# A change to a kernel

A Trainium2 kernel in raw Bass. Each change is traced through the code before it is run; then its result is given, and at the end why.

## The inputs

The reference program's inputs, by name, type and shape:

~~~text
x: float32 [2, 2048, 512]
ctx_1024: float32 [2, 77, 512]
L0_attn_Wz: float32 [4, 512, 128]
L0_attn_bz: float32 [4, 128]
L0_attn_Wh: float32 [4, 512, 128]
L0_attn_bh: float32 [4, 128]
L0_attn_Wg: float32 [512, 512]
L0_attn_bg: float32 [512]
L0_xattn_Wq: float32 [512, 512]
L0_xattn_bq: float32 [512]
L0_xattn_Wk: float32 [512, 512]
L0_xattn_bk: float32 [512]
L0_xattn_Wv: float32 [512, 512]
L0_xattn_bv: float32 [512]
L0_xattn_Wo: float32 [512, 512]
L0_xattn_bo: float32 [512]
L0_ffn_gate_W: float32 [512, 4]
L0_ffn_gate_b: float32 [4]
L0_ffn_W1: float32 [4, 512, 512]
L0_ffn_b1: float32 [4, 512]
L0_ffn_g1: float32 [4, 512]
L0_ffn_be1: float32 [4, 512]
L0_ffn_W2: float32 [4, 512, 512]
L0_ffn_b2: float32 [4, 512]
L0_ffn_g2: float32 [4, 512]
L0_ffn_be2: float32 [4, 512]
~~~

## The kernel

This version passes the check below. Parts that the changes do not touch are left out, as marked.

~~~python
from contextlib import ExitStack
import numpy as np
import concourse.bass as bass
from concourse import mybir
F32, F32R, I32 = mybir.dt.float32, mybir.dt.float32r, mybir.dt.int32
ACT = mybir.ActivationFunctionType
ALU = mybir.AluOpType
AX = mybir.AxisListType
P = 128
B, S, D = 2, 2048, 512
T = B * S
KC = D // P
CH = 512
TPC = CH // P
NCH = T // CH
NT = T // P
CPB = S // CH
NH, DH = 16, 32
HPG = P // DH
SK = 77
GK = HPG * SK
NE = 4
EPS = 1e-5
MASKED = 2.0 ** 99
# ... lines 25 to 31 stand in the diff
EARLY = 2 * EARLY_CH * TPC - (NE - 1)
PLANNED = max(EARLY, NSLOT - EARLY)
FRONT = 18
HI, LO = 0, 1
SQ = 32
ROUTE_CHOSEN, ROUTE_COUNTED, ROUTE_SHIFTED, ROUTE_WEIGHED, NROUTE = 7, 11, 13, 21, 28
TERMS = ((HI, HI), (HI, LO), (LO, HI))
ROW_BZ, ROW_BH, ROW_BG, ROW_BQ, ROW_BK, ROW_G1, ROW_BE1 = 0, 4, 8, 12, 16, 20, 36
NROWS = 52
TABW = NE * REG // P
def need(engine, semaphore, value):
    if isinstance(value, int) and value <= 0:
        return
    engine.wait_ge(semaphore, value)
def need_alone(engine, semaphore, value, passed):
    need(engine, semaphore, value)
    engine.sem_inc(passed, 1)
def decoder_layer(nc, io, out, scratch_kind="Internal"):
    ctx = ExitStack()
    with ctx:
        def sb(name, shape, dt):
            return ctx.enter_context(nc.sbuf_tensor(name, shape, dt))
        def sem(name):
            return ctx.enter_context(nc.semaphore(name))
        def sems(names):
            return [sem(n) for n in names.split()]
        def dram(name, shape, dt):
            return nc.dram_tensor(name, shape, dt, kind=scratch_kind).ap()
        x1_d = dram("x1_rows", [T, D], F32)
        xf_d = dram("xf_rows", [T + P, D], F32)
        slots_d = dram("slot_table", [NE * REG, 2], I32)
        v_d = dram("value_rows", [B, SK, D], F32)
        ws_d = dram("expert_parts", [2 * NE, 2, KC, P, D], F32)
        x_v = io["x"].rearrange("b (c j p) f -> (b c) p j f", j=TPC, p=P)
        x1_v = x1_d.rearrange("(c j p) f -> c p j f", j=TPC, p=P)
        xf_v = xf_d[0:T, :].rearrange("(n p) f -> n p f", p=P)
        xf_quarters = xf_d.rearrange("t (q f) -> (t q) f", q=KC)
        xf_sq = xf_d[0:T, :].rearrange("(c b r) f -> c r b f", b=CH // SQ, r=SQ)
        out_v = out[0:T, :].rearrange("(n p) f -> n p f", p=P)
        KB_ = 256
        R = sb("operands", [P, 136 * KB_], F32R)
        r_base = nc.sbuf_base - 136 * 1024
        F = sb("rows", [P, 64 * KB_], F32)
        def r_at(kb, n):
            return R[:, int(kb * KB_):int(kb * KB_) + n]
        def f_at(kb, n):
            return F[:, int(kb * KB_):int(kb * KB_) + n]
        def w_at(kb):
            return r_at(kb, 2 * KC * D).rearrange("p (a k f) -> p a k f", a=2, k=KC)
        wz, wk, wh, wg, wv = (w_at(kb) for kb in (0, 16, 32, 99.25, 115.25))
        wq, wo = wk, wv
        kblk = r_at(48, 2 * B * KC * GK).rearrange("p (a b m g) -> p a b m g", a=2, b=B, m=KC)
        xnT = w_at(67.25)
        hTr = w_at(83.25)
        w_stage = r_at(131.25, 2 * D).rearrange("p (a f) -> p a f", a=2)
        zeros_r = r_at(131.25, 4 * KB_)
        ctxT = r_at(83.25, 2 * KC * B * SK).rearrange("p (a k n) -> p a k n", a=2, k=KC)
        kT = r_at(91.25, 2 * B * KC * SK).rearrange("p (a b m s) -> p a b m s", a=2, b=B, m=KC)
        ring = f_at(0, 3 * TPC * D).rearrange("p (r j f) -> p r j f", r=3, j=TPC)
        xn = f_at(24, TPC * D).rearrange("p (j f) -> p j f", j=TPC)
        za = f_at(32, 2 * CH).rearrange("p (i t) -> p i t", i=2)
        zb = f_at(36, CH)
        w_late = f_at(38, D)
        hT = f_at(40, KC * CH).rearrange("p (m t) -> p m t", m=KC)
        gate = f_at(48, 2 * CH).rearrange("p (i t) -> p i t", i=2)
        ghT = f_at(52, KC * CH).rearrange("p (m t) -> p m t", m=KC)
        w_raw = f_at(60, 2 * D).rearrange("p (i f) -> p i f", i=2)
        raw_wk, raw_wv, raw_wz, raw_wh, raw_wg = (f_at(kb, KC * D).rearrange("p (k f) -> p k f", k=KC)
                                                  for kb in (32, 40, 16, 8, 48))
        ctx_rows = f_at(24, B * D).rearrange("p (b f) -> p b f", b=B)
        v_rows = f_at(56, B * D).rearrange("p (b f) -> p b f", b=B)
        bv_rows = f_at(60, D)
        prow = f_at(63.25, P)[0:NROWS]
        tab0 = f_at(62, TABW * 2).bitcast(I32).rearrange("p (n w) -> p n w", w=2)
        x1T, qT, outT = (w_at(kb) for kb in (0, 32, 99.25))
        last_hi = [r_at(kb, 2 * CH).rearrange("p (m t) -> p m t", m=2) for kb in (48, 57.625)]
        last_lo = [r_at(kb, 2 * CH).rearrange("p (m t) -> p m t", m=2) for kb in (131.25, 4)]
        A = nc.alloc_sbuf_tensor_at("whole_operands", [P, 21 * KB_], F32, offset=r_base + 72 * 1024 + 256)
        pT = A[:, 0:16 * KB_].rearrange("p (i h t) -> p i h t", i=2, h=HPG)
        v_keys = A[:, 16 * KB_:20 * KB_].rearrange("p (b f) -> p b f", b=B)
        wide_gate_p, wide_gate = (half_kb.rearrange("p (k e) -> p k e", k=KC)
                                  for half_kb in (A[:, 20 * KB_:20 * KB_ + P], f_at(58, P)))
        turned_early, turned_late = (half_kb.rearrange("p (b e) -> p b e", b=TPC)
                                     for half_kb in (A[:, 20 * KB_ + P:21 * KB_], f_at(58.5, P)))
        mask_r = r_at(67.25, GK)
        ident_r = r_at(96.25, P)
# ... lines 118 to 139 left out
        before = sb("before", [P, P], F32)
# ... lines 141 to 325 left out
        def tiles_of(engine, tile, known=()):
# ... lines 327 to 335 left out
            for i in range(FRONT):
                tile(i // 2, i % 2, lambda count=5: by_tile(i, count), NSLOT - 1 - i)
            engine.wait_ge(plan_ready, 2)
            with engine.Fori(FRONT // 2, (NSLOT - 5) // 2) as n:
# ... lines 340 to 347 left out
        def in_squares(n, u):
            return u == 0 and (not isinstance(n, int) or n >= SQUARES_N)
        def gathers(n, u):
            return 16 * (P // SQ * n - (P // SQ - 1) * SQUARES_N) if in_squares(n, u) else 16 * n
        def slot_loads(n, u):
            return 16 * ((KC + 1) * n - KC * SQUARES_N) if in_squares(n, u) else 16 * n
# ... lines 354 to 356 left out
        def _(sp):
# ... lines 358 to 514 left out
            def load_slots(n, u):
# ... lines 516 to 520 left out
                if in_squares(n, u):
# ... lines 522 to 587 left out
        def _(pe):
# ... lines 589 to 898 left out
                probs_to_keys(c, 3, 0)
                early_experts.append(expert_at(pe, 2))
                pe.wait_ge(s_read, TPC * HPG * KC * NCH)
                rows_in(0, 0)
                probs_to_keys(c, 3, 1)
                xf_to_features(c - 1, c, 2)
                attend(c, 3)
                xf_to_features(c - 1, c, 3)
                pe.wait_ge(experts_ready, 1)
                prime(m1_bank[0])
                rows_in(0, 1)
                gate_scores(c)
            pe.wait_ge(consts_done, 1)
            pe.wait_ge(late_lo, NCH)
            pe.wait_ge(z_ready, KC * NCH)
            queries(0, -1, 0)
            pe.wait_ge(features_read, rows_read(-1, 3))
            for j in range(2):
                gated_back(NCH - 1, j)
            pe.wait_ge(b_ready, KC * NCH)
            pe.wait_ge(gate_ready, KC * NCH)
            pe.wait_ge(mask_ready, 2)
            pe.wait_ge(k_placed, 16 * 2 * HPG)
            queries(0, -1, 1)
            scores(0, 0, (0, 1))
            scores(0, 0, (2, 3))
            for j in range(2, TPC):
                gated_back(NCH - 1, j)
            queries(0, -1, 2)
            scores(0, 1, (0, 1))
            queries(0, -1, 3)
            scores(0, 1, (2, 3))
            pe.wait_ge(a_t_read, A_T_GROUPS)
            pe.wait_ge(v_in, 16)
            first_turn()
            b_turn(1, back2=False)
            for c in range(2, EARLY_CH + 1):
                b_turn(c)
            b_turn(EARLY_CH + 1, totals=True)
            for c in range(EARLY_CH + 2, NCH - 1):
                b_turn(c)
            def expert_product(dst, e, w, stationary, terms=range(len(TERMS))):
                for t in terms:
                    a, a2 = TERMS[t]
                    for k in range(KC):
                        last = nc.tensor.matmul(
                            dst, stationary[:, a, k, :],
                            weights[:, w, bass.ds(e, 1), a2, k, :].rearrange("p e f -> p (e f)"),
                            start=False, stop=(t == len(TERMS) - 1 and k == KC - 1), skip_group_check=True)
                return last
            def rows_in(n, u):
                i = 2 * n + u
                pe.wait_ge(gathered[u], 16 * (n + 1))
                need(pe, cx_lo, i - 1)
                for k in range(KC):
                    last = nc.tensor.transpose(cx_bank[u][:, k * P:(k + 1) * P],
                                               xg[u].rearrange("p (f k) -> p k f", k=KC)[:, k], ident[:, :])
                last.then_inc(cx_done[u], 1)
            def first_product(i, u, e):
                pe.wait_ge(experts_ready, 2 * e + 1)
                pe.wait_ge(m1_filled, i + 1)
                pe.wait_ge(cx_hi, i + 1)
                expert_product(m1_bank[u], e, 0, xT, (0, 1))
                pe.wait_ge(cx_lo, i + 1)
                expert_product(m1_bank[u], e, 0, xT, (2,)).then_inc(m1_done, 1)
            def hidden_in(i, u):
                pe.wait_ge(n1_ready, i + 1)
                need(pe, hl_ready, i)
                for k in range(KC):
                    last = nc.tensor.transpose(ch_bank[:, k * P:(k + 1) * P], n1[u][:, k * P:(k + 1) * P], ident[:, :])
                last.then_inc(ch_done, 1)
            def second_product(i, u, e, between=None):
                pe.wait_ge(experts_ready, 2 * e + 2)
                pe.wait_ge(m2_filled, i + 1)
                pe.wait_ge(hh_ready, i + 1)
                expert_product(m2_bank[u], e, 1, hTc, (0, 1))
                pe.wait_ge(hl_ready, i + 1)
                if between is not None:
                    hidden_in(*between)
                expert_product(m2_bank[u], e, 1, hTc, (2,)).then_inc(m2_done, 1)
# ... lines 979 to 988 stand in the diff
                if early == 0:
                    pe.wait_ge(features_read, rows_read(tail, 3))
                    prime(m2_bank[0])
                    gate_products(tail_bank, tail).then_inc(tail_gate_done, 1)
                if early == 1:
                    pe.wait_ge(tail_pos_read, 1)
                    prime(m2_bank[1])
# ... lines 996 to 1002 stand in the diff
                    position_products(tail_bank, True).then_inc(tail_pos_done, 1)
            last, tail = NCH - 1, NCH
            early_experts = []
            last_turn(last, early_experts)
            for j in range(TPC):
                project(last, tail, j)
            positions(last - 1, tail, "r")
            first_product(0, 0, early_experts[0])
            for j in range(2):
                xf_to_features(last, tail, j)
            pe.wait_ge(mm_read, mm_num(tail, "o3") + 1)
            prime(m1_bank[1])
            first_product(1, 1, early_experts[1])
            for j in range(2, TPC):
                xf_to_features(last, tail, j)
            rows_in(1, 0)
            pe.wait_ge(mm_read, mm_num(tail, "r") + 1)
            tiles_of(pe, c_tile, early_experts)
        @block.scalar
        def _(act):
            def hi_part(dst, src, scale=1.0):
                return nc.scalar.activation(dst, src, ACT.Copy, scale=scale)
            act.dma_start(ctx_rows[0:SK], io["ctx_1024"].rearrange("b s f -> s b f")).then_inc(ctx_in, 16)
            act.dma_start(raw_wk, io["L0_xattn_Wk"].rearrange("(k p) f -> p k f", p=P)).then_inc(wk_in, 16)
            act.wait_ge(const_ready, 1)
            nc.scalar.activation(warm, ident[:, 0:1], ACT.Sigmoid)
            def weight_hi(w, raw, loaded, count):
                act.wait_ge(loaded, count)
                hi_part(w[:, HI], raw).then_inc(w_hi, 1)
            def x_hi(c, ks=range(KC)):
                for k in ks:
                    act.wait_ge(a_t_done, t_group(c) + k + 1)
                    hi_part(xnT[:, HI, k, :], t_bank[k % 2]).then_inc(xnT_hi, 1)
            for half_k in range(2):
                act.wait_ge(ctxT_done, half_k + 1)
                hi_part(ctxT[:, HI, 2 * half_k:2 * half_k + 2, :],
                        t_bank[half_k][:, 0:2 * B * SK].rearrange("p (k n) -> p k n", k=2)).then_inc(ctxT_hi, 1)
            weight_hi(wk, raw_wk, wk_in, 16)
            weight_hi(wv, raw_wv, wv_in, 32)
            weight_hi(wz, raw_wz, wz_in, 64)
            x_hi(0, (0, 1))
            weight_hi(wh, raw_wh, wh_in, 64)
            act.wait_ge(pcol_ready, 1)
            for m in range(KC):
                act.wait_ge(k_done, m + 1)
                nc.scalar.activation(kT[:, HI, :, m, :], k_bank[m][:, 0:B * SK].rearrange("p (b s) -> p b s", b=B),
                                     ACT.Identity, bias=pcol[:, ROW_BK + m:ROW_BK + m + 1]).then_inc(k_hi, 1)
            x_hi(0, (2, 3))
            weight_hi(wg, raw_wg, wg_in, 16)
            def h_hi(c, m):
                act.wait_ge(h_ready, 4 * c + m + 1)
                hi_part(hTr[:, HI, m, :], hT[:, m, :]).then_inc(hT_hi, 1)
            def split_piece_hi(c, n):
                act.wait_ge(split_in[n % 2], 16 * (2 * c + n // 2 + 1))
                need(act, split_out, 16 * (4 * c + n))
                hi_part(w_stage[:, HI], w_raw[:, n % 2]).then_inc(split_hi, 1)
            def x1_hi(c, ks):
                for k in ks:
                    act.wait_ge(b_t_done, t_num(c - 1, f"x{k}") + 1)
                    hi_part(x1T[:, HI, k, :], tb(c - 1, f"x{k}")).then_inc(x1T_hi, 1)
            def late_part(w, a, c, first):
                k = c if first else c - KC
                return w[:, a, k, :] if isinstance(c, int) else w[:, a, bass.ds(k, 1), :].rearrange("p k f -> p (k f)")
            def late_weight_hi(c, first):
                act.wait_ge(late_in, 16 * (c + 1))
                hi_part(late_part(wo if first else wq, HI, c, first), w_late, 1.0 if first else Q_SCALE).then_inc(late_hi, 1)
            def a_chunk(c, early, first=False, last=False):
                for m in range(KC):
                    n = 4 * c + m
                    if m:
                        h_hi(c, m - 1)
                    act.wait_ge(z_done, n + 1)
                    need(act, h_ready, n - 1)
                    nc.scalar.activation(za[:, m % 2, :], z_bank[m % 2], ACT.Sigmoid,
                                         bias=pcol[:, ROW_BZ + m:ROW_BZ + m + 1]).then_inc(z_ready, 1)
                    if first and m == 2:
                        act.wait_ge(zero_out, 32)
                    if last and m == 2:
                        late_weight_hi(c, early)
                    if m == (2 if first else 1) or m == 3:
# ... lines 1083 to 1277 left out
            def rows_hi(n, u):
                act.wait_ge(cx_done[u], n + 1)
                need(act, m1_done, 2 * n + u)
                if in_squares(n, u):
# ... lines 1282 to 1298 left out
            def hidden(i, e, after=None, behind=False):
                if after == 1:
# ... lines 1301 to 1307 left out
                if after is not None and after >= 2 and not behind:
# ... lines 1309 to 1312 left out
                if after is not None and after >= 2 and behind:
                    deviations(i, True, True)
                if after is not None and after < 2:
# ... lines 1316 to 1326 left out
            def c_tile(n, u, coming, after):
                i = 2 * n + u
                early = i if isinstance(i, int) else FRONT
                experts = coming()
                if after >= 2:
                    fill_first(i + 2, u, experts[4])
                if early < 2:
                    hidden(i, experts[2])
                    act.wait_ge(primed, 3 + early)
                fill_second(i, u, experts[2])
                if early >= 2:
                    hidden(i, experts[2], after, in_squares(n + 1 + u, 1 - u))
# ... lines 1339 to 1341 left out
                if early >= 1:
                    weighed_be2(*((n, 0) if u else (n - 1, 1)), experts[1])
                if after >= 1:
                    hidden_norm(i + 1, 1 - u)
                if after >= 3:
# ... lines 1347 to 1370 left out
        def _(dve):
# ... lines 1372 to 1732 left out
            def first_tiles(experts):
                for e in experts:
# ... lines 1735 to 1756 left out
            def plan_experts(at, count, part):
                experts, rows = tile_e[:, 0:count], tile_row[:, 0:count]
                if part == 0:
                    plan_step(V.tensor_tensor(experts, tile_ge[:, 0, 0:count], tile_ge[:, 1, 0:count], ALU.add))
                    plan_step(V.tensor_tensor(experts, experts, tile_ge[:, 2, 0:count], ALU.add))
                else:
                    plan_step(V.tensor_copy(plan_e[:, at:at + count], experts))
# ... lines 1764 to 2009 left out
            def rows_lo(n, u):
                dve.wait_ge(cx_hi, 2 * n + u + 1)
                if in_squares(n, u):
# ... lines 2013 to 2036 left out
            def gather_rows(n, u):
                need(dve, gathered[u], gathers(n, u))
                dve.wait_ge(slots_in[u], slot_loads(n + 1, u))
                if in_squares(n, u):
# ... lines 2041 to 2071 left out
            def c_tile(n, u, coming, after):
                i = 2 * n + u
                last = (n, 0) if u else (n - 1, 1)
                early = i if isinstance(i, int) else FRONT
# ... lines 2076 to 2079 left out
                if after >= 3 and in_squares(n + 1 + u, 1 - u):
# ... lines 2081 to 2085 left out
                if after == 1:
                    inverse(i, True, False)
                    norm_shift(i + 1)
                if early < ROOTS_FROM:
                    add_eps(i, after >= 2, early >= 1)
                if after >= 5:
# ... lines 2092 to 2094 left out
                if early >= ROOTS_FROM:
                    inverse(i + (after < 2), after >= 2, True)
                if after >= 2:
# ... lines 2098 to 2109 left out
                if after >= 2:
                    statistics(i + 2, 0, m1_bank[u], m1_done, c1_stat)
                    moments(i + 2, 0, c1_stat, c1_aggr)
                if after >= 3:
# ... lines 2114 to 2179 left out
        def _(pool):
# ... lines 2181 to 2283 left out
            def gather(n, u, parts=range(P // SQ)):
# ... lines 2285 to 2289 left out
                if in_squares(n, u):
# ... lines 2291 to 2325 left out
            def c_tile(n, u, coming, after):
                i = 2 * n + u
                early = i if isinstance(i, int) else FRONT
# ... lines 2329 to 2332 left out
                if u == 0 and after >= 4 and in_squares(n + 2, 0):
                    gather(n + 2, 0, (2, 3))
                if after >= 5 and in_squares(n + 2 + u, 1 - u):
                    gather(n + 2 + u, 1 - u, (0, 1))
                elif after >= 5:
# ... lines 2338 to 2370 left out
~~~

## The check

Each version is built for the chip and then run in the instruction-level simulator with its race detector on. The run must end, and the outputs must be finite and agree with the reference within bounds. A version can fail by a data race, a semaphore race, a deadlock, NaN or inf, wrong values, a read of memory that it has not written, or a refusal by the build. The simulator fills memory that was never written with NaN and refuses most reads of bytes that still belong to an earlier tile.

## Change 1, to the kernel above

~~~diff
--- before.py
+++ after.py
@@ -25,7 +25,7 @@
 Q_SCALE = -float(DH) ** -0.5
 NSLOT = 2 * T // P + NE - 1
 ROOTS_FROM = 2
-SQUARES_FROM = 14
+SQUARES_FROM = 18
 SQUARES_N = SQUARES_FROM // 2
 REG = (T // P + NE + 2) * P
 EARLY_CH = NCH - 4
@@ -979,10 +979,12 @@
             def prime(bank):
                 nc.tensor.matmul(bank, weights[:, 0, 0, HI, 0, 0:P], weights[:, 0, 0, HI, 0, :], start=True,
                                  stop=True).then_inc(primed, 1)
+            def hidden_before(n, u):
+                return u == 1 and in_squares(n + 2, 0)
             def c_tile(n, u, coming, after):
                 i = 2 * n + u
                 early = i if isinstance(i, int) else FRONT
-                if after >= 2:
+                if after >= 2 and not hidden_before(n, u):
                     hidden_in(i, u)
                 if after >= 3 and not in_squares(n + 1 + u, 1 - u):
                     rows_in(n + 1 + u, 1 - u)
@@ -996,7 +998,8 @@
                 experts = coming()
                 if after >= 2:
                     first_product(i + 2, u, experts[4])
-                second_product(i, u, experts[2], (i + 1, 1 - u) if 1 <= after < 3 else None)
+                second_product(i, u, experts[2],
+                               (i + 1, 1 - u) if 1 <= after < 3 or hidden_before(n + u, 1 - u) else None)
                 if early == 0:
                     pe.wait_ge(tail_gate_read, 1)
                     pe.wait_ge(route, NROUTE * last + ROUTE_COUNTED)
~~~

### Trace

1. The diff, hunk by hunk.
- Hunk 1: `SQUARES_FROM` goes from 14 to 18, so `SQUARES_N` goes from 7 to 9. It feeds `in_squares`, `gathers` and `slot_loads` (semaphores `gathered[0]`, `slots_in[0]`) on all five engines.
- Hunk 2: new predicate `hidden_before(n, u)` = `u == 1 and in_squares(n + 2, 0)`. PE skips `hidden_in(i, u)` at the head of such a tile. It touches `ch_bank`, `n1[u]`, `n1_ready`, `hl_ready`, `ch_done`.
- Hunk 3: `second_product` gets `between = (i + 1, 1 - u)` when `hidden_before(n + u, 1 - u)` holds.

2. Constants. T = 4096, NSLOT = 64 + 3 = 67. FRONT = 18, so tiles 0 to 17 (n = 0 to 8) are unrolled with `after` = 66 - i. The loop runs n = 9 to 30, tiles 18 to 61. Tiles 62 to 66 follow in lines that are left out.

3. Is `in_squares` consistent for a register n? It returns true for every non-integer n with u = 0. Printed calls in the loop use n, n + 1 or n + 2, smallest 9, and 9 >= `SQUARES_N` = 9. Both forms agree, with no margin. A call with n - 1 would break this. `last = (n - 1, 1)` carries u = 1, where the predicate is false for any n.

4. Do the counts still join? `gathers(9, 0)` = 16 * (36 - 27) = 144 = 16 * 9, nine plain gathers. `gathers(10, 0)` = 16 * 13, four more parts. `slot_loads(9, 0)` = 16 * (45 - 36) = 144, and `slot_loads(10, 0)` = 224, five more loads. PE `rows_in(n, 0)` now also runs for n = 7, 8 and waits for `gathered[0]` >= 128, 144, the plain counts. Its guard `not in_squares(n + 1 + u, 1 - u)` matches the guards on DVE and Pool. The bodies of `gather`, `load_slots`, `rows_hi` and `rows_lo` are left out.

5. Is each `hidden_in` issued once? For an even tile (n, 0), hunk 3 tests `hidden_before(n, 1)`, the same expression that the odd tile (n, 1) tests for its skip. It first holds at n + 2 >= 9, n = 7. Tile 14 issues `hidden_in(15, 1)` inside its second product and tile 15 skips. For an odd tile, `hidden_before(n + 1, 0)` is false, so even tiles keep their head call. In the loop, n = 20: head `hidden_in(40, 0)`, then `hidden_in(41, 1)` between, and tile 41 skips.

6. The tail. Tile 62 (after 4): head call for 62, between for 63; tile 63 skips. Tile 64 (after 2): head call, between for 65. Tile 65 (after 1): no head call, between for 66. Tile 66 has after 0, u = 0, n = 33: `hidden_before(33, 1)` = `in_squares(35, 0)`, true for an integer and for a register. The new condition parses as `(1 <= after < 3) or hidden_before(...)`, and the second term has no test on `after`. In the passing version tile 66 received `None`; now it receives `(67, 1)`.

7. What does `hidden_in(67, 1)` wait for? `pe.wait_ge(n1_ready, i + 1)` asks for 68. The tiles are 0 to 66, and `n1_ready` is counted one per tile, so it ends at 67. The printed producer on ScalarE is `if after >= 1: hidden_norm(i + 1, 1 - u)`: tile 65 normalises tile 66, and tile 66 with after 0 issues none. The body of `hidden_norm` and the tail call are left out. The guards `early >= 1`, `after == 1` and `if after >= 1` only have meaning if `c_tile` also runs with after 0, and the front passes `NSLOT - 1 - i`, which gives 0 at i = 66. PE therefore stops before the last `expert_product(m2_bank[u], e, 1, hTc, (2,))`, and `m2_done` never reaches 67.

8. The moved call in the steady state. Tile 14 on PE: `first_product(16)`, two terms of the second product, wait `hl_ready` >= 15, then `n1_ready` >= 16. ScalarE issues `hidden_norm(15, 1)` in its tile 14, after `weighed_be2(6, 1)` for tile 13, whose product is finished. No printed wait there needs `m2_done` of tile 14. The lines between are left out, so a cycle at tile 14 is not shown. The overwrite of `ch_bank` follows `need(pe, hl_ready, 15)`, the same wait as at the old place. That wait guards the bank.

9. Is `hTc` overwritten early? `ch_done` for tile 15 now fires before the third term of tile 14, which reads `hTc[:, LO]`. The writers of `hTc` and their waits are left out. The passing version already issues this order at tiles 64 and 65, which suggests a wait on `m2_done` but does not show it. A race here stays possible and unproven.

10. Weighing. The counts of hunk 1 join and the pairing holds for tiles 14 to 65. The race of step 9 is possible and would be met earlier, but no printed line shows it. The wait at tile 66 for `n1_ready` >= 68 cannot be met on any schedule, so it ranks first. The expected result is that PE blocks in the last tile, the readers of `m2_done` block behind it, and the run ends in a deadlock.

Verdict before the run: it deadlocks (chance of passing: 5 in 100).

### Result

The version deadlocked.

~~~text
DeadlockException: Deadlock detected!
simulate(): machine quiescent with 5 timeline(s) still parked — deadlock:
  The program has branches, so an instruction said to be still to come may never run.
  Core 0: PE is stuck at I-8890 (EventSemaphore, just before kernel.py:968): n1_ready (Sem221) is 67 and must be >= 68. Everything found on this core that adds to it has run; ACT I-12581 (Activation, kernel.py:1328) is the last in program order.
  Core 0: PL is stuck at I-18030 (EventSemaphore, just before kernel.py:2321): y2_ready (Sem225) is 66 and must be >= 67. DVE I-17134 (TensorScalarPtr, kernel.py:2074) would add 1, but comes 12 instructions after I-17109, where DVE is stuck.
  Core 0: DVE is stuck at I-17109 (EventSemaphore, just before kernel.py:2023): m2_done (Sem213) is 66 and must be >= 67. PE I-8898 (Matmult, kernel.py:944) would add 1, but comes 8 instructions after I-8890, where PE is stuck.
  Core 0: ACT is stuck at I-12702 (EventSemaphore, just before kernel.py:1301): c2_aggr (Sem217) is 66 and must be >= 67. DVE I-17113 (BNStatsAggregate, kernel.py:2026) would add 1, but comes 3 instructions after I-17109, where DVE is stuck.
  Core 0: SP is stuck at I-1309 (EventSemaphore, just after kernel.py:523): added0 (Sem246) is 528 and must be >= 544. PL I-18033 (DMACopy, kernel.py:2321) would add 16, but comes 2 instructions after I-18030, where PL is stuck.
~~~

## Trying a fix

Step 7 found this fault: PE's `n1_ready` is 67 and must be >= 68 because hunk 3 hands tile 66 `(67, 1)`. The other four parked engines follow from it. The repair must tie both alternatives of that condition to `after >= 1`; the skip in `c_tile` already has `after >= 2`.

~~~diff
--- before.py
+++ after.py
@@ -1000,5 +1000,5 @@
                     first_product(i + 2, u, experts[4])
                 second_product(i, u, experts[2],
-                               (i + 1, 1 - u) if 1 <= after < 3 or hidden_before(n + u, 1 - u) else None)
+                               (i + 1, 1 - u) if after >= 1 and (after < 3 or hidden_before(n + u, 1 - u)) else None)
                 if early == 0:
                     pe.wait_ge(tail_gate_read, 1)
~~~

Tile 66 again gets `None`, so PE issues its last product and `m2_done` can reach 67, which frees the other four engines. Tiles 14 to 65 keep the change: each `hidden_in` is still issued once, including 65 and 66. The patch moves no count. What remains is a fault the deadlock hid, such as the early `ch_done` of step 9 or wrong values; the run reached the last tile, so this weighs little. Chance of passing: 88 in 100.

The patched version passed the check.

The run confirms the cure: with the last tile excluded, the check ends without a deadlock, and no fault showed behind it (not run on a chip). The patch gives up nothing of the change: `SQUARES_FROM` stays 18, and the moved `hidden_in` stays for the odd tiles 15 to 63. The head condition already tests `after >= 2` and needs no mending. No hunk of the change was tested alone, so none is proven by itself.

## Why change 1 failed

A wait for more than the sum of all increments never passes; here the producer, ScalarE, guards `hidden_norm(i + 1, 1 - u)` with `if after >= 1`, and the message shows `n1_ready` at 67 after everything found that adds to it had run. Before the change, the lower bound of `1 <= after < 3` kept PE to the same tiles. A chip would hang too: the Trainium skill, "Debugging Trainium Hangs", names unsatisfiable semaphore waits as a cause of hangs.

The trace in hindsight. Step 6 decided it, with "the second term has no test on `after`"; step 7 drew the wait from it. One sentence of step 7 is false: `early >= 1` sets tile 0 apart and `after == 1` picks out tile 65, so neither needs a tile with `after` 0; of the three, only `if after >= 1` points to one. Its conclusion holds. Step 3's "n, n + 1 or n + 2" is also false: for u = 1, Pool's `in_squares(n + 2 + u, 1 - u)` tests n + 3. The bare `n` of `in_squares(n, u)` is the parameter of helpers such as `rows_hi`, whose calls in the loop are mostly left out. In the printed lines of `c_tile`, the calls with second argument 0 start at n + 2 = 11. So the two forms agree at those calls, but "smallest 9" and "no margin" are not shown.

Step 7 inferred the tail call and the one-per-tile count around left-out lines, and the message bears out both. Steps 4, 8 and 9 also rested on left-out lines. The patched version passed, so neither a count mismatch nor a cycle at tile 14 stopped it. The `hTc` race that step 9 left open was not reported, although the patched version keeps that order; this is shown in the simulator only.

To carry over. When a new predicate is joined with `or` to the condition that issues work for tile i + 1 in a software pipeline, evaluate it at the last tile. Compare the wait value it produces with the total number of increments that the producer's own guard allows.
